# Score and running-maximum matmuls widened to all 128 contraction rows, with the spare rows of the query and key tiles zero-filled

A Trainium2 kernel in raw Bass, reviewed for correctness before it was run.

## The reference

~~~python
import numpy as np
import jax
import jax.numpy as jnp
def _softmax(x, axis=-1):
    return jax.nn.softmax(x, axis=axis)
def _gelu(x):
    return jax.nn.gelu(x, approximate=True)
def _silu(x):
    return jax.nn.silu(x)
def _sigmoid(x):
    return jax.nn.sigmoid(x)
def _layernorm(x, axis=-1, eps=1e-05):
    m = jnp.mean(x, axis=axis, keepdims=True)
    v = jnp.var(x, axis=axis, keepdims=True)
    return (x - m) / jnp.sqrt(v + eps)
def _scatter_add(tgt, idx, src, axis=0):
    return tgt.at[idx].add(src)
def _segment_sum(src, seg, n):
    return jax.ops.segment_sum(src, seg, n)
kernel_name = 'mk_seq_preln_d1_jaxref_r2_cea20f'
def setup_inputs(seed: int=0):
    np.random.seed(seed)
    _w = jnp.asarray
    def _L0_attn_setup():
        import jax, jax.numpy as jnp
        import numpy as np
        import math
        D_MODEL = 512
        N_HEADS = 16
        HEAD_DIM = D_MODEL // N_HEADS
        BAND_RADIUS = 2
        BAND_VAL = 0.1
        def _band_mask(S, dtype):
            i = jnp.arange(S)
            band = (jnp.abs(i[:, None] - i[None, :]) <= BAND_RADIUS).astype(dtype) * BAND_VAL
            return band[None, None, :, :]
        key = jax.random.key(seed)
        ks = jax.random.split(key, 12)
        B, S = (4, 1024)
        scale = 1.0 / math.sqrt(D_MODEL)
        inp = {'x': jax.random.normal(ks[0], (B, S, D_MODEL), dtype=jnp.float32), 'ocr_context': jax.random.normal(ks[1], (B, S, D_MODEL), dtype=jnp.float32), 'Wq': jax.random.normal(ks[2], (D_MODEL, D_MODEL), dtype=jnp.float32) * scale, 'bq': jnp.zeros((D_MODEL,), dtype=jnp.float32), 'Wk': jax.random.normal(ks[3], (D_MODEL, D_MODEL), dtype=jnp.float32) * scale, 'bk': jnp.zeros((D_MODEL,), dtype=jnp.float32), 'Wv': jax.random.normal(ks[4], (D_MODEL, D_MODEL), dtype=jnp.float32) * scale, 'bv': jnp.zeros((D_MODEL,), dtype=jnp.float32), 'Wo': jax.random.normal(ks[5], (D_MODEL, D_MODEL), dtype=jnp.float32) * scale, 'bo': jnp.zeros((D_MODEL,), dtype=jnp.float32), 'ocr_bias': jax.random.normal(ks[6], (D_MODEL,), dtype=jnp.float32)}
        return inp
    _L0_attn_in = _L0_attn_setup()
    def _L0_ffn_setup():
        import jax, jax.numpy as jnp
        import numpy as np
        BLOCK_SIZE = 32
        FP6_E2M3_MAX = 7.5
        def _build_fp6_e2m3_grid():
            vals = set()
            for bits in range(64):
                s = bits >> 5 & 1
                e = bits >> 3 & 3
                m = bits & 7
                v = m / 8.0 if e == 0 else (1.0 + m / 8.0) * 2.0 ** (e - 1)
                vals.add(-v if s else v)
            return np.array(sorted(vals), dtype=np.float32)
        _GRID = jnp.asarray(_build_fp6_e2m3_grid())
        def _nearest_on_grid(x, grid):
            idx = jnp.clip(jnp.searchsorted(grid, x), 0, grid.shape[0] - 1)
            idx_lo = jnp.maximum(idx - 1, 0)
            v_hi = grid[idx]
            v_lo = grid[idx_lo]
            return jnp.where(jnp.abs(x - v_lo) <= jnp.abs(x - v_hi), v_lo, v_hi)
        def _mx_quantize(t, eps=1e-30):
            rows, K = t.shape
            blocks = t.reshape(rows, K // BLOCK_SIZE, BLOCK_SIZE)
            scales = jnp.maximum(jnp.max(jnp.abs(blocks), axis=-1) / FP6_E2M3_MAX, eps)
            q = _nearest_on_grid(blocks / scales[..., None], _GRID)
            return (q, scales)
        key = jax.random.key(seed)
        k1, k2, k3 = jax.random.split(key, 3)
        x = jax.random.normal(k1, (8, 4096, 512), dtype=jnp.float32)
        weight = jax.random.normal(k2, (512, 512), dtype=jnp.float32) * 0.02
        bias = jax.random.normal(k3, (512,), dtype=jnp.float32) * 0.02
        return {'x': x, 'weight': weight, 'bias': bias}
    _L0_ffn_in = _L0_ffn_setup()
    _d = {'L0_attn_x': _L0_attn_in['x'], 'L0_attn_ocr_context': _L0_attn_in['ocr_context'], 'L0_attn_Wq': _L0_attn_in['Wq'], 'L0_attn_bq': _L0_attn_in['bq'], 'L0_attn_Wk': _L0_attn_in['Wk'], 'L0_attn_bk': _L0_attn_in['bk'], 'L0_attn_Wv': _L0_attn_in['Wv'], 'L0_attn_bv': _L0_attn_in['bv'], 'L0_attn_Wo': _L0_attn_in['Wo'], 'L0_attn_bo': _L0_attn_in['bo'], 'L0_attn_ocr_bias': _L0_attn_in['ocr_bias'], 'L0_ffn_weight': _L0_ffn_in['weight'], 'L0_ffn_bias': _L0_ffn_in['bias']}
    _x0 = _d['L0_attn_x']
    _d['L0_attn_x'] = jax.random.normal(jax.random.fold_in(jax.random.key(seed), 1), (4, 2048, 512), dtype=_x0.dtype)
    del _x0
    return _d
def reference(L0_attn_x, L0_attn_ocr_context, L0_attn_Wq, L0_attn_bq, L0_attn_Wk, L0_attn_bk, L0_attn_Wv, L0_attn_bv, L0_attn_Wo, L0_attn_bo, L0_attn_ocr_bias, L0_ffn_weight, L0_ffn_bias):
    def _L0_attn_ref(x, ocr_context, Wq, bq, Wk, bk, Wv, bv, Wo, bo, ocr_bias):
        import jax, jax.numpy as jnp
        import numpy as np
        import math
        D_MODEL = 512
        N_HEADS = 16
        HEAD_DIM = D_MODEL // N_HEADS
        BAND_RADIUS = 2
        BAND_VAL = 0.1
        def _band_mask(S, dtype):
            i = jnp.arange(S)
            band = (jnp.abs(i[:, None] - i[None, :]) <= BAND_RADIUS).astype(dtype) * BAND_VAL
            return band[None, None, :, :]
        B, S, _ = x.shape
        q = x @ Wq.T + bq + ocr_bias
        k = x @ Wk.T + bk
        v = x @ Wv.T + bv
        q = q.reshape(B, S, N_HEADS, HEAD_DIM).transpose(0, 2, 1, 3)
        k = k.reshape(B, S, N_HEADS, HEAD_DIM).transpose(0, 2, 1, 3)
        v = v.reshape(B, S, N_HEADS, HEAD_DIM).transpose(0, 2, 1, 3)
        scores = jnp.einsum('bhsd,bhtd->bhst', q, k) / math.sqrt(HEAD_DIM)
        scores = scores + _band_mask(S, scores.dtype)
        attn = jax.nn.softmax(scores, axis=-1)
        out = jnp.einsum('bhst,bhtd->bhsd', attn, v)
        out = out.transpose(0, 2, 1, 3).reshape(B, S, D_MODEL)
        return out @ Wo.T + bo
    def _L0_ffn_ref(x, weight, bias):
        import jax, jax.numpy as jnp
        import numpy as np
        BLOCK_SIZE = 32
        FP6_E2M3_MAX = 7.5
        def _build_fp6_e2m3_grid():
            vals = set()
            for bits in range(64):
                s = bits >> 5 & 1
                e = bits >> 3 & 3
                m = bits & 7
                v = m / 8.0 if e == 0 else (1.0 + m / 8.0) * 2.0 ** (e - 1)
                vals.add(-v if s else v)
            return np.array(sorted(vals), dtype=np.float32)
        _GRID = jnp.asarray(_build_fp6_e2m3_grid())
        def _nearest_on_grid(x, grid):
            idx = jnp.clip(jnp.searchsorted(grid, x), 0, grid.shape[0] - 1)
            idx_lo = jnp.maximum(idx - 1, 0)
            v_hi = grid[idx]
            v_lo = grid[idx_lo]
            return jnp.where(jnp.abs(x - v_lo) <= jnp.abs(x - v_hi), v_lo, v_hi)
        def _mx_quantize(t, eps=1e-30):
            rows, K = t.shape
            blocks = t.reshape(rows, K // BLOCK_SIZE, BLOCK_SIZE)
            scales = jnp.maximum(jnp.max(jnp.abs(blocks), axis=-1) / FP6_E2M3_MAX, eps)
            q = _nearest_on_grid(blocks / scales[..., None], _GRID)
            return (q, scales)
        batch_shape = x.shape[:-1]
        in_features = x.shape[-1]
        x2 = x.astype(jnp.float32).reshape(-1, in_features)
        w2 = weight.astype(jnp.float32)
        xq, xs = _mx_quantize(x2)
        wq, ws = _mx_quantize(w2)
        xd = (xq * xs[..., None]).reshape(x2.shape)
        wd = (wq * ws[..., None]).reshape(w2.shape)
        out = xd @ wd.T + bias
        return out.reshape(*batch_shape, -1)
    x = L0_attn_x
    x = x + _L0_attn_ref(_layernorm(x, axis=-1), L0_attn_ocr_context, L0_attn_Wq, L0_attn_bq, L0_attn_Wk, L0_attn_bk, L0_attn_Wv, L0_attn_bv, L0_attn_Wo, L0_attn_bo, L0_attn_ocr_bias)
    x = x + _L0_ffn_ref(_layernorm(x, axis=-1), L0_ffn_weight, L0_ffn_bias)
    return x
_drawn_inputs = setup_inputs
def setup_inputs(seed=0):
    import zlib
    import numpy as np
    out = dict(_drawn_inputs(seed))
    spreads = {'L0_attn_bq': (0.0, 0.753),
     'L0_attn_bk': (0.0, 0.8),
     'L0_attn_bv': (0.0, 0.1),
     'L0_attn_bo': (0.0, 0.1)}
    factors = {'L0_ffn_bias': 3.17}
    for name, (base, spread) in spreads.items():
        noise = np.random.default_rng([zlib.crc32(name.encode()), seed]).standard_normal(out[name].shape)
        drawn = base * np.exp(spread * noise) if base else spread * noise
        out[name] = jnp.asarray(drawn.astype(out[name].dtype))
    for name, factor in factors.items():
        out[name] = (out[name] * factor).astype(out[name].dtype)
    return out
~~~

## The kernel before

This version passed the check below.

Parts that the change does not touch are left out, as marked.

~~~python
import itertools
import math
from contextlib import ExitStack
import concourse.bass as bass
from concourse import mybir
F32 = mybir.dt.float32
F32R = mybir.dt.float32r
FP8 = mybir.dt.float8e4
ALU = mybir.AluOpType
ACT = mybir.ActivationFunctionType
AX = mybir.AxisListType
P = 128
D = 512
KB = D // P
B, S = 4, 2048
CH = 512
TT = CH // P
NCH = B * S // CH
QC = S // CH
HD = 32
HG = 4
NHG = D // (HG * HD)
NG = NHG * B
KT = S // P
SCALE = 1.0 / math.sqrt(HD)
BAND_R, BAND_V = 2, 0.1
EPS = 1e-5
FP6_MAX, QBLK, Q_EPS = 7.5, 32, 1e-30
NB = D // QBLK
NDEN = QC * HG * CH // P
NU = NG * QC
LEAD = 4
ROWS = 3 * HD
RING_M = 4
MAXES = HG * TT * QC
TURN_AFTER = 8
RING_Q = 3
GRID = 64.0
# ... lines 39 to 46 left out
def build(nc, x, wq, wk, wv, wo, bq, bk, bv, bo, ocr_bias, ffn_w, ffn_b, out):
    x_ch = x.rearrange("(c t p) d -> c p t d", t=TT, p=P)
    out_ch = out.rearrange("(c t p) d -> c p t d", t=TT, p=P)
    def dram(name, shape):
        return nc.dram_tensor(name, shape, F32, kind="Internal").ap()
# ... lines 52 to 61 left out
    with ctx:
        def sem(name):
            return ctx.enter_context(nc.semaphore(name))
        ident = ctx.enter_context(nc.sbuf_tensor("ident", [P, P], F32))
        band_f = ctx.enter_context(nc.sbuf_tensor("band_f", [P, P + 2 * BAND_R], F32))
        q_st = ctx.enter_context(nc.sbuf_tensor("q_st", [P, RING_Q, HG, CH], F32R))
        k_even = ctx.enter_context(nc.sbuf_tensor("k_even", [P, QC, HG, CH], F32R))
        part_max = ctx.enter_context(nc.sbuf_tensor("part_max", [P, 2, HG * TT, QC], F32))
        neg_max = ctx.enter_context(nc.sbuf_tensor("neg_max", [P, HG * TT], F32))
        shift = ctx.enter_context(nc.sbuf_tensor("shift", [HG * TT, P], F32R))
# ... lines 72 to 92 left out
LN_STEPS = TT + 6
def project(nc, sem, ident, band_f, stream, stores, x_ch, wq, wk, wv, wo, bq, bk, bv, bo, ocr_bias, ffn_w, ffn_b, out_ch,
# ... lines 95 to 107 left out
    NP = 3 * KB
    RING = 4
    AHEAD = MAXES + HG * LEAD + 1
    TURN_PLACE = MAXES + TURN_AFTER
    def places(c, n):
# ... lines 113 to 115 left out
        return range(ends[i] + count * n // NP, ends[i] + count * (n + 1) // NP)
    def max_of(place):
        at = place - (place > TURN_PLACE)
        return at // MAXES, at % MAXES
    ctx = ExitStack()
    with ctx:
        def sb(name, shape, dt=F32):
            return ctx.enter_context(nc.sbuf_tensor(name, shape, dt))
# ... lines 124 to 133 left out
        bo_row, xb = sb("bo_row", [P, D]), sb("xb", [P, TT, D])
        wo_hi, wo_lo, wd_hi, wd_lo = (k_even[:, i] for i in range(4))
        fw_q, fw_d = v_st[:, 0, :].bitcast(FP8).rearrange("p (t d) -> p t d", t=TT), w_raw[:, 2]
        peak, qs, qr = sb("w_peak", [P, TT, NB]), sb("w_qs", [P, TT, NB]), sb("w_qr", [P, TT, NB])
        fw, wo_raw = w_raw[:, 0], w_raw[:, 1]
        ps_t = ctx.enter_context(nc.psum_tensor("ps_t", [P, KB, CH], F32))
        ps_p = ctx.enter_context(nc.psum_tensor("ps_p", [P, RING, CH], F32))
        block = ctx.enter_context(nc.Block())
        @block.gpsimd
        def _(pool):
            nc.gpsimd.memset(ident[:], 0.0).then_inc(consts, 1)
            nc.gpsimd.memset(band_f[:], math.exp(BAND_V)).then_inc(consts, 1)
            nc.gpsimd.memset(eps[:], EPS).then_inc(consts, 1)
            pool.wait_ge(consts, 3)
            nc.gpsimd.affine_select(out=ident[:], in_=ident[:], compare_op=ALU.not_equal, fill=1.0, base=0,
                                    pattern=[[-1, P]], channel_multiplier=1).then_inc(consts, 1)
            nc.gpsimd.affine_select(out=band_f[:], in_=band_f[:], compare_op=ALU.is_ge, fill=1.0, base=0,
                                    pattern=[[1, P + 2 * BAND_R]], channel_multiplier=-1).then_inc(consts, 1)
            pool.wait_ge(consts, 5)
            nc.gpsimd.affine_select(out=band_f[:], in_=band_f[:], compare_op=ALU.is_ge, fill=1.0, base=2 * BAND_R,
                                    pattern=[[-1, P + 2 * BAND_R]], channel_multiplier=1).then_inc(consts, 1)
            def add_bias(c):
                pool.wait_ge(x_loaded, 16 * c + 16)
                at_least(pool, xb_out, 16 * c)
                nc.gpsimd.tensor_tensor(xb[:], xin[:], bo_row[:].unsqueeze(1).to_broadcast([P, TT, D]),
                                        ALU.add).then_inc(xb_ready, 1)
            pool.wait_ge(bo_loaded, 16)
            pool.wait_ge(xhat_ready, TT)
            add_bias(0)
            add_bias(1)
            pool.wait_ge(wo_hi_done, 1)
            nc.gpsimd.tensor_tensor(wo_lo, wo_raw, f32(wo_hi), ALU.subtract).then_inc(wo_split, 1)
            with pool.Fori(2, 5) as c:
                add_bias(c)
            pool.wait_ge(late_out, 64)
            pool.wait_ge(xb_ready, 5)
            nc.gpsimd.memset(f32(k_even[ROWS:ROWS + 1]), 1.0).then_inc(ones_set, 1)
            pool.wait_ge(ones_set, 1)
            with pool.Fori(5, NCH) as c:
                add_bias(c)
        @block.sync
        def _(sp):
            sp.dma_start(xin[:], x_ch[0]).then_inc(x_loaded, 16)
            for n, w in enumerate((wq, wk, wv)):
                sp.dma_start(w_raw[:, n], w.rearrange("(k p) n -> p k n", p=P)).then_inc(w_loaded[n], 16)
                if n > 0:
                    continue
                for m, b in enumerate((bq, bk, ocr_bias)):
                    sp.dma_start(bias[:, m, :], b).then_inc(b_loaded, 16)
                sp.dma_start(bv_row[:], bv.partition_broadcast(P)).then_inc(b_loaded, 16)
                sp.dma_start(bo_row[:], bo.partition_broadcast(P)).then_inc(bo_loaded, 16)
            def store_xb(c):
                sp.wait_ge(xb_ready, c + 1)
                sp.dma_start(xb_d[c], xb[:]).then_inc(xb_out, 16)
            def load_x(c):
                store_xb(c - 1)
                sp.wait_ge(xhat_ready, TT * c)
                sp.dma_start(xin[:], x_ch[c]).then_inc(x_loaded, 16)
            def load_first(i, r):
                tile, parts, loaded, u = ((k_even, (k_hi_d, k_lo_d, k_hi_d), k_loaded, i) if i < QC else
                                          (q_st, (q_hi_d, q_hi_d, q_lo_d), q_loaded, i - QC))
                sp.dma_start(f32(tile[r * HD:(r + 1) * HD, u]),
                             parts[r][u].rearrange("(h d) t -> d h t", d=HD)).then_inc(loaded[u], 16)
            def chunk(c, more, first=False, second=False, last=False, beside=lambda n: None):
# ... lines 198 to 211 left out
                if last:
                    sp.wait_ge(max_taken, TURN_PLACE + 1)
                    sp.dma_start(f32(q_st[ROWS:ROWS + 1, 0]).rearrange("o h (t q) -> o (h t) q", q=P),
                                 f32(shift[:])).then_inc(shift_loaded, 16)
                sp.wait_ge(bank_free, RING + NP * c + NP)
# ... lines 217 to 227 left out
            load_x(1)
            chunk(0, True, True)
            chunk(1, True, second=True)
            with sp.Fori(2, QC + 1) as c:
                chunk(c, True)
# ... lines 233 to 243 left out
        def _(v):
# ... lines 245 to 261 left out
            def fw_scales():
                v.wait_ge(fw_loaded, 16)
                nc.vector.tensor_reduce(peak[:], blocks(fw), AX.X, ALU.max, apply_absolute_value=True).then_inc(fw_quant, 1)
                v.wait_ge(fw_quant, 1)
                nc.vector.tensor_scalar(qs[:], peak[:], GRID / FP6_MAX, GRID * Q_EPS, ALU.mult, ALU.max).then_inc(fw_quant, 1)
# ... lines 267 to 280 left out
            def take(c, n):
                for place in places(c, n):
                    v.wait_ge(max_scored, place + 1)
                    if place == TURN_PLACE:
                        nc.vector.tensor_copy(shift[:], ps_t[0:HG * TT, place % RING_M, 0:P]).then_inc(max_taken, 1)
                        continue
                    unit, j = max_of(place)
# ... lines 288 to 290 left out
                    if place == MAXES:
                        v.wait_ge(max_taken, MAXES)
                        nc.vector.tensor_reduce(neg_max[:], part_max[:, 0], AX.X, ALU.max, negate=True).then_inc(max_row, 1)
            def chunk(c, more, split_w=lambda n: None, first=False, second=False, take=lambda c, n: None):
                split_w(0)
# ... lines 296 to 336 left out
        def _(act):
# ... lines 338 to 343 left out
            def chunk(c, more, split_w=lambda n: None, first=False, second=False):
                split_w(0)
                for k in range(KB):
                    act.wait_ge(turned, KB * c + k + 1)
                    if k == 0:
                        at_least(act, proj_done, NP * c)
                    nc.scalar.activation(x_hi[:, k, :], ps_t[:, k, :], ACT.Copy).then_inc(xt_hi, 1)
                if first:
                    act.wait_ge(bias_ready, 1)
                for n in range(2 * NHG):
# ... lines 354 to 357 left out
                    if 4 <= n < 4 + KB and second:
                        act.wait_ge(wd_turned, n - 3)
                        nc.scalar.activation(wd_hi[:, n - 4, :], ps_t[:, n - 4, :], ACT.Copy).then_inc(wd_hi_done, 1)
                    act.wait_ge(proj_done, NP * c + n + 1)
                    at_least(act, part_out[n % RING], 64 * c + 32 * (n // RING))
# ... lines 363 to 368 left out
            std_of(0)
            chunk(0, True, split_w, True)
            chunk(1, True, second=True)
            with act.Fori(2, NCH - 1) as c:
                chunk(c, True)
            chunk(NCH - 1, False)
        @block.tensor
        def _(pe):
            def turn(c):
# ... lines 378 to 380 left out
                for k in range(KB):
                    for t in range(TT):
                        last = nc.tensor.transpose(ps_t[:, k, t * P:(t + 1) * P], xhat[:, t, k * P:(k + 1) * P], ident[:])
                    last.then_inc(turned, 1)
            def turn_weights():
                pe.wait_ge(fw_quant, 5)
                for k in range(KB):
                    for t in range(TT):
                        last = nc.tensor.transpose(ps_t[:, k, t * P:(t + 1) * P], fw_d[:, t, k * P:(k + 1) * P], ident[:])
                    last.then_inc(wd_turned, 1)
            def products(c, n):
# ... lines 392 to 394 left out
                for k in range(KB):
                    if n == 0:
                        pe.wait_ge(xt_lo, KB * c + k + 1)
                    if n < 2 * NHG:
                        w, cols = n // NHG, slice(n % NHG * P, n % NHG * P + P)
                        terms = ((w_hi[:, w, k, cols], x_hi[:, k, :]), (w_hi[:, w, k, cols], x_lo[:, k, :]),
                                 (w_lo[:, w, k, cols], x_hi[:, k, :]))
                    else:
                        toks = slice(n % TT * P, n % TT * P + P)
                        terms = ((x_hi[:, k, toks], w_hi[:, 2, k, :]), (x_hi[:, k, toks], w_lo[:, 2, k, :]),
                                 (x_lo[:, k, toks], w_hi[:, 2, k, :]))
                    for j, (lhs, rhs) in enumerate(terms):
                        last = nc.tensor.matmul(ps_p[:, n % RING], lhs, rhs, start=(k == 0 and j == 0),
                                                stop=(k == KB - 1 and j == 2))
                last.then_inc(proj_done, 1)
            def ahead(c, n):
                for place in places(c, n):
                    at_least(pe, max_taken, place - RING_M + 1)
                    if place == TURN_PLACE:
                        pe.wait_ge(max_row, 1)
                        nc.tensor.transpose(ps_t[0:HG * TT, place % RING_M, 0:P], neg_max[:], ident[:]).then_inc(max_scored, 1)
                        continue
                    unit, j = max_of(place)
                    n_, h, t = j // (HG * TT), j // TT % HG, j % TT
                    if j == 0:
                        pe.wait_ge(q_loaded[unit], 48)
                    if unit == 0 and j % (HG * TT) == 0:
                        pe.wait_ge(k_loaded[n_], 48)
                    nc.tensor.matmul(ps_t[:, place % RING_M, :], q_st[0:ROWS, unit, h, t * P:(t + 1) * P],
                                     k_even[0:ROWS, n_, h, :], start=True, stop=True).then_inc(max_scored, 1)
            pe.wait_ge(consts, 6)
            turn(0)
            for n in range(NP):
                products(0, n)
            turn(1)
            for n in range(NP):
                if n == 3:
                    turn_weights()
                products(1, n)
            with pe.Fori(2, NCH - 3) as c:
                turn(c)
                for n in range(NP):
                    products(c, n)
            for c in range(NCH - 3, NCH):
                if c > NCH - 3:
                    pe.wait_ge(max_taken, places(c, 0)[0])
                turn(c)
                for n in range(NP):
                    products(c, n)
                    ahead(c, n)
def attend_and_finish(nc, sem, ident, band_f, stream, stores, q_hi_d, q_lo_d, k_hi_d, k_lo_d, v_d, xb_d, wo_hi_d, wo_lo_d, wd_hi_d,
                      wd_lo_d, o_d, sum_d, rec_d, out_ch):
    ST = NU * KT
    NM = ST // 2
    RING_S = 3
    SLOTS = 6
    PAIRS = KT // 2
    PAIR_RING = 6
    CHAINS = 2
    MERGES = [(PAIRS - 1 - c) // CHAINS for c in range(CHAINS)]
    SUM_AT = 11
    JOIN_AT = 1
    FIRST_OUT = 6
    SUM_AFTER = HG * (SUM_AT + LEAD) + HG // 2
    q_st, k_even, part_max, neg_max, shift, q_loaded, k_loaded, ones_set, max_scored, max_taken, max_row, shift_loaded = stream
    part_out, v_out, late_out, xb_out, bias_out = stores
    v_loaded = [sem(f"v_loaded{i}") for i in range(QC)]
    key_ones = sem("key_ones")
    scored, p_ready, banded, paired = sem("scored"), sem("p_ready"), sem("banded"), sem("paired")
    merged = [sem(f"merged{i}") for i in range(CHAINS)]
    joined = sem("joined")
# ... lines 466 to 480 left out
    QS = TT + 3
# ... lines 482 to 499 left out
    sum_places = {sum_place(unit): unit for unit in range(NU)}
    sums_to = list(itertools.accumulate(int(place in sum_places) for place in range(sum_place(NU - 1) + 1)))
    def max_at(s, m):
        at = HG * (s + KT + LEAD) + m
        return at // MAXES, at % MAXES
    def sum_bank(unit):
        return ps_m[:, sum_place(unit) % RING_M] if unit < NU - 1 else ps_t[:, 0]
    def merges_to(m):
        return MERGES[m % PAIRS % CHAINS] * (m // PAIRS) + m % PAIRS // CHAINS
    ctx = ExitStack()
    with ctx:
        def sb(name, shape, dt=F32):
            return ctx.enter_context(nc.sbuf_tensor(name, shape, dt))
        k_odd = sb("k_odd", [P, QC, HG, CH], F32R)
        k_st = (k_even, k_odd)
        v_sb = sb("v_sb", [P, KT, P])
        p_sb = sb("p_sb", [P, SLOTS, HG, CH])
        pair = sb("pair", [P, PAIR_RING, HG, CH])
# ... lines 518 to 520 left out
        ps_a = ctx.enter_context(nc.psum_tensor("ps_a", [P, KB, CH], F32))
        ps_b = ctx.enter_context(nc.psum_tensor("ps_b", [P, RING_M, CH], F32))
        ps_s, ps_o, ps_m = ps_a[:, 0:RING_S], ps_a[:, RING_S], ps_b
        o_first = sb("o_first", [P, NHG, CH])
        o_hi, o_lo = (k_even[:, 0], q_st[:, 1]), (q_st[:, 2], k_odd[:, 0])
        wo_hi, wo_lo, wd_hi, wd_lo = k_even[:, 2], k_even[:, 3], k_odd[:, 1], k_odd[:, 2]
        t_hi, t_lo = k_odd[:, 3], q_st[:, 0]
        x1 = (p_sb[:, 4], p_sb[:, 5], p_sb[:, 0])
        y, xd, y_q = p_sb[:, 1], p_sb[:, 2], v_sb[:, 0:TT, :].bitcast(FP8)
        res = (pair[:, 2], pair[:, 3])
        def o_rec(c):
            return pair[:, 4] if c > 1 and c % 2 == 0 else f32(k_even[:, 1])
        def o_raw(c):
            return p_sb[:, 3] if c > 1 and c % 2 == 0 else o_first
        eps2 = sb("eps2", [P, 1])
        peak, qs, qr = sb("peak", [P, TT, NB]), sb("qs", [P, TT, NB]), sb("qr", [P, TT, NB])
        stats, mom = sb("stats2", [P, TT, 6]), sb("mom2", [P, 4, TT])
        std, rstd, nmr = sb("std2", [P, TT]), sb("rstd2", [P, TT]), sb("nmr", [P, TT])
        ps_t, ps_r = ps_a, ps_b
        block = ctx.enter_context(nc.Block())
        @block.sync
        def _(sp):
            def load_q(unit):
                i = unit % RING_Q
                for r, part in enumerate((q_hi_d, q_hi_d, q_lo_d)):
                    sp.dma_start(f32(q_st[r * HD:(r + 1) * HD, i]),
                                 part[unit].rearrange("(h d) t -> d h t", d=HD)).then_inc(q_loaded[i], 16)
            def load_k(g, u):
                for r, part in enumerate((k_hi_d, k_lo_d, k_hi_d)):
                    sp.dma_start(f32(k_st[g % 2][r * HD:(r + 1) * HD, u]),
                                 part[QC * g + u].rearrange("(h d) t -> d h t", d=HD)).then_inc(k_loaded[u], 16)
            def load_v(g, u):
                sp.dma_start(v_sb[:, u * TT:(u + 1) * TT, :],
                             v_d[QC * g + u].rearrange("t p d -> p t d")).then_inc(v_loaded[u], 16)
            def put_shift(unit):
                sp.wait_ge(max_taken, turn_no(unit) + 1)
                sp.dma_start(f32(q_st[ROWS:ROWS + 1, unit % RING_Q]).rearrange("o h (t q) -> o (h t) q", q=P),
                             f32(shift[:])).then_inc(shift_loaded, 16)
            def store_o(unit):
                sp.wait_ge(o_copied, unit + 1)
                sp.dma_start(o_d[unit], o_st[:]).then_inc(o_out, 16)
            def store_sum(unit):
                sp.wait_ge(sum_copied, unit + 1)
                sp.dma_start(sum_d[unit], sum_st[::HD, :]).then_inc(sum_out, 16)
            def load_den(g):
                sp.wait_ge(sum_out, 16 * QC * (g + 1))
                sp.dma_start(den[:], keys_of(sum_d, g)).then_inc(den_loaded, 16)
            def store_rec(g):
                sp.wait_ge(den_inverted, g + 1)
# ... lines 570 to 599 left out
            for unit in range(NU + 1):
                g, u = unit // QC, unit % QC
                for kt in range(KT):
                    s = KT * unit + kt
                    if unit > 0:
                        if kt == SUM_AT + 1 and unit < NU:
# ... lines 606 to 614 left out
                    if 0 < g and u == 0 and kt == 3:
                        sp.wait_ge(pv_done, KT * unit)
                        load_v(g, QC - 1)
                    if g + 1 < NG:
                        if kt in (5, 8) and u < 2:
                            sp.wait_ge(scored, HG * KT * QC * g)
                            load_k(g + 1, 2 * u + (kt == 8))
                        if u == QC - 1 and kt in (7, 11, 15):
                            n = (kt - 7) // 4
                            sp.wait_ge(pv_done, KT * unit + TT * (n + 1))
                            load_v(g + 1, n)
                    if 0 < unit < NU - 2 and kt == 1:
                        sp.wait_ge(scored, HG * KT * unit)
                        load_q(unit + 2)
                    if kt == KT - 2 and unit + 1 < NU:
                        put_shift(unit + 1)
                    if unit == NU - QC and kt == 6:
                        sp.wait_ge(scored, HG * KT * QC * (NG - 1))
                        sp.dma_start(f32(wo_hi), wo_hi_d).then_inc(wo_in[0], 16)
                    if unit == NU - QC and kt == 11:
# ... lines 635 to 641 left out
                    if unit == NU - 1 and kt == 5:
                        load_o(1)
                    if unit == NU - 1 and kt == KT - 1:
                        sp.wait_ge(pv_done, ST - 4)
                        sp.wait_ge(paired, NM - 2)
                        load_xb(0)
            load_xb(1)
            sp.wait_ge(scored, HG * ST)
            sp.dma_start(f32(wd_hi), wd_hi_d).then_inc(wd_in, 16)
            sp.dma_start(f32(wd_lo), wd_lo_d).then_inc(wd_in, 16)
# ... lines 652 to 662 left out
                    load_den(NG - 1)
                if c == 3:
                    store_rec(NG - 1)
            for i in range(2):
                sp.wait_ge(out_done[i], 16 * (NCH // 2))
            sp.wait_ge(o_out, 16 * NU)
            sp.wait_ge(sum_out, 16 * NU)
            sp.wait_ge(rec_out, 16 * NG)
        @block.tensor
        def _(pe):
            def free_bank(place):
                old = place - RING_M
                if old in sum_places:
                    pe.wait_ge(sum_copied, sum_places[old] + 1)
                else:
                    at_least(pe, max_taken, old + 1 - sums_to[max(old, 0)])
                return place % RING_M
            def maximum(unit, j):
                g, u = unit // QC, unit % QC
                n, h, t = j // (HG * TT), j // TT % HG, j % TT
                if j == 0:
                    pe.wait_ge(q_loaded[unit % RING_Q], 48 * (unit // RING_Q + 1))
                if u == 0 and j % (HG * TT) == 0:
                    pe.wait_ge(k_loaded[n], 48 * (g + 1))
                bank = free_bank(max_place(unit, j))
                nc.tensor.matmul(ps_m[:, bank, :], q_st[0:ROWS, unit % RING_Q, h, t * P:(t + 1) * P],
                                 k_st[g % 2][0:ROWS, n, h, :], start=True, stop=True).then_inc(max_scored, 1)
            def turn(unit):
                bank = free_bank(turn_place(unit))
                pe.wait_ge(max_row, unit + 1)
                nc.tensor.transpose(ps_m[0:HG * TT, bank, 0:P], neg_max[:], ident[:]).then_inc(max_scored, 1)
            def ahead(unit, j):
                if unit < NU:
                    maximum(unit, j)
                if j == TURN_AFTER - 1 and unit <= NU:
                    turn(unit - 1)
            def score(s, h):
                unit, kt = s // KT, s % KT
                if h == 0 and s == KT * QC:
                    pe.wait_ge(ones_set, 2)
                if h == 0 and kt == 0:
                    pe.wait_ge(shift_loaded, 16 * (unit + 1))
                at_least(pe, p_ready, HG * s + h - RING_S + 1)
                nc.tensor.matmul(ps_s[:, (HG * s + h) % RING_S, :],
                                 k_st[unit // QC % 2][0:ROWS + 1, kt // TT, h, kt % TT * P:(kt % TT + 1) * P],
                                 q_st[0:ROWS + 1, unit % RING_Q, h, :], start=True, stop=True).then_inc(scored, 1)
            def weigh(s):
                unit, kt = s // KT, s % KT
                if kt == 0:
                    at_least(pe, o_copied, unit)
                if unit % QC == 0 and kt % TT == 0:
                    pe.wait_ge(v_loaded[kt // TT], 16 * (unit // QC + 1))
                pe.wait_ge(p_ready, HG * (s + 1))
                if near(s):
                    pe.wait_ge(banded, bands_to[s])
                for h in range(HG):
                    last = nc.tensor.matmul(ps_a[h * HD:(h + 1) * HD, RING_S, :], v_sb[:, kt, h * HD:(h + 1) * HD],
                                            p_sb[:, s % SLOTS, h, :], start=(kt == 0), stop=(kt == KT - 1))
                last.then_inc(pv_done, 1)
            def add_keys(unit):
                if unit == 0:
                    pe.wait_ge(key_ones, 1)
                if unit < NU - 1:
                    free_bank(sum_place(unit))
                pe.wait_ge(joined, 16 * (unit + 1))
                for h in range(HG):
                    last = nc.tensor.matmul(sum_bank(unit)[h * HD:(h + 1) * HD, :], ones[:],
                                            pair[:, (PAIRS * (unit + 1) - 1) % PAIR_RING, h, :], start=True, stop=True)
                last.then_inc(sum_done, 1)
            def burst(s):
                if 3 <= s < ST + 3:
                    weigh(s - 3)
                    weigh(s - 2)
                if s >= KT and s % KT == SUM_AT:
                    add_keys(s // KT - 1)
            def out_part(c, t, k):
                if t == 0:
# ... lines 740 to 743 left out
                for j, (lhs, rhs) in enumerate(terms):
                    if c == 0 and t == 0 and k == 0 and j != 1:
                        pe.wait_ge(wo_in[j // 2], 16)
                    last = nc.tensor.matmul(ps_r[:, t, :], lhs, rhs, start=(k == 0 and j == 0),
                                            stop=(k == NHG - 1 and j == 2))
                if k == NHG - 1:
                    last.then_inc(out_projected, 1)
            def between_scores(kt, h):
# ... lines 752 to 754 left out
                if k == 0:
                    pe.wait_ge(max_taken, turn_no(NU - 1) + 1)
                    if t == sum_place(NU - 2) % RING_M:
                        pe.wait_ge(sum_copied, NU - 1)
                out_part(0, t, k)
# ... lines 760 to 816 left out
        def _(act):
            def copy_o(unit):
                act.wait_ge(pv_done, KT * (unit + 1))
                at_least(act, o_out, 16 * unit)
                nc.scalar.activation(o_st[:], ps_o, ACT.Copy).then_inc(o_copied, 1)
# ... lines 822 to 825 left out
            def high(c):
                for k in range(KB):
                    act.wait_ge(turned2, KB * c + k + 1)
                    if k == 0:
                        at_least(act, ffn_done, TT * c)
                    nc.scalar.activation(t_hi[:, k, :], ps_t[:, k, :], ACT.Copy).then_inc(t_hi_done, 1)
            def normalise(c):
                act.wait_ge(ln2_steps, LN_STEPS * c + LN_STEPS)
# ... lines 834 to 844 left out
            for s in range(ST):
# ... lines 846 to 849 left out
                for h in range(HG):
                    if h == HG // 2 and unit > 0:
                        if kt == 1:
                            copy_o(unit - 1)
                        if kt == SUM_AT:
                            copy_sum(unit - 1)
                    act.wait_ge(scored, HG * s + h + 1)
                    nc.scalar.activation(p_sb[:, s % SLOTS, h, :], ps_s[:, (HG * s + h) % RING_S, :], ACT.Exp,
                                         scale=SCALE).then_inc(p_ready, 1)
# ... lines 859 to 875 left out
        def _(v):
            def take(unit, j):
                n, col = j // (HG * TT), j % (HG * TT)
                v.wait_ge(max_scored, max_no(unit, j) + 1)
                nc.vector.tensor_reduce(part_max[:, unit % 2, col, n:n + 1], ps_m[:, max_place(unit, j) % RING_M, :],
                                        AX.X, ALU.max).then_inc(max_taken, 1)
            def rows(unit):
                v.wait_ge(max_taken, max_no(unit, MAXES - 1) + 1)
                nc.vector.tensor_reduce(neg_max[:], part_max[:, unit % 2], AX.X, ALU.max, negate=True).then_inc(max_row, 1)
            def turn(unit):
                v.wait_ge(max_scored, turn_no(unit) + 1)
                at_least(v, shift_loaded, 16 * unit)
                nc.vector.tensor_copy(shift[:], ps_m[0:HG * TT, turn_place(unit) % RING_M, 0:P]).then_inc(max_taken, 1)
            def ahead(unit, j):
                if unit < NU:
# ... lines 891 to 907 left out
            def quantise(c, between):
                b3 = [P, TT, NB, QBLK]
                for t in range(TT):
                    v.wait_ge(y_ready, TT * c + t + 1)
                    nc.vector.tensor_reduce(peak[:, t, :], y[:, t, :].rearrange("p (b k) -> p b k", k=QBLK), AX.X,
                                            ALU.max, apply_absolute_value=True).then_inc(quant, 1)
                between(0)
                v.wait_ge(quant, QS * c + TT)
# ... lines 916 to 971 left out
            for m in range(NM):
                for s in (2 * m, 2 * m + 1):
                    for h in range(HG):
                        ahead(*max_at(s, h))
                        if h == 1 and s % 2 == 0 and s > 0:
                            spread_band(s - 2)
                            spread_band(s - 1)
                    if s == KT * (NU - 1) - 2:
                        scale_o(0)
                    if s >= KT * (NU - 1):
                        last_unit(s % KT)
                if m % (QC * PAIRS) == PAIRS + 1 and m > 2 * PAIRS:
                    invert(m // (QC * PAIRS) - 1)
# ... lines 985 to 987 left out
            norm_factors(0)
            quantise(0, lambda j: None)
            for n in range(CHAINS):
                v.wait_ge(merged[n], 16 * MERGES[n] * NU)
            for c in range(NCH):
                if c + 1 < NCH:
                    residual(c + 1, (0, 1))
                low(c)
                if c + 1 < NCH:
                    residual(c + 1, (2, 3))
                    norm_factors(c + 1)
                    quantise(c + 1, lambda j: [last_sum(c, t) for t in ((0,), (1, 2), (3,))[j]])
                else:
                    for t in range(TT):
                        last_sum(c, t)
                if c == 2:
                    invert(NG - 1)
        @block.gpsimd
        def _(pool):
            nc.gpsimd.memset(eps2[:], EPS).then_inc(consts2, 1)
            pool.wait_ge(consts2, 1)
            nc.gpsimd.memset(f32(k_odd[ROWS:ROWS + 1]), 1.0).then_inc(ones_set, 1)
            pool.wait_ge(ones_set, 2)
            def join(unit):
                m = PAIRS * (unit + 1) - 1
                for n in range(CHAINS):
                    pool.wait_ge(merged[n], 16 * MERGES[n] * (unit + 1))
                pool.dma_start(pair[:, m % PAIR_RING], pair[:, (m - 1) % PAIR_RING], accum_op=ALU.add).then_inc(joined, 16)
            for m in range(NM):
                s = 2 * m
                pool.wait_ge(p_ready, HG * (s + 2))
                if near(s) or near(s + 1):
                    pool.wait_ge(banded, bands_to[s + 1])
                n, old = m % PAIRS, m - PAIR_RING
                if old >= 0 and old % PAIRS < PAIRS - CHAINS:
                    pool.wait_ge(merged[old % PAIRS % CHAINS], 16 * merges_to(old + CHAINS))
                elif old >= 0 and old % PAIRS == PAIRS - CHAINS:
                    pool.wait_ge(joined, 16 * (old // PAIRS + 1))
                elif old >= 0:
                    pool.wait_ge(sum_done, old // PAIRS + 1)
                nc.gpsimd.tensor_tensor(pair[:, m % PAIR_RING], p_sb[:, s % SLOTS], p_sb[:, (s + 1) % SLOTS],
                                        ALU.add).then_inc(paired, 1)
                if n >= CHAINS:
                    at_least(pool, merged[n % CHAINS], 16 * (merges_to(m) - 1))
                    pool.wait_ge(paired, m + 1)
                    pool.dma_start(pair[:, m % PAIR_RING], pair[:, (m - CHAINS) % PAIR_RING],
                                   accum_op=ALU.add).then_inc(merged[n % CHAINS], 16)
                if n == JOIN_AT and m > PAIRS:
                    join(m // PAIRS - 1)
            join(NU - 1)
            def store(c):
                if c == 0:
                    pool.wait_ge(bias_out, 16 * NCH)
                pool.wait_ge(res_ready, TT * c + TT)
                pool.dma_start(out_ch[c], res[c % 2], accum_op=ALU.add).then_inc(out_done[c % 2], 16)
            for c in range(2, NCH):
                b = c % 2
                if c == 2:
                    pool.wait_ge(o_split, 2 * NHG)
                pool.wait_ge(o_in[b], 16 * (c // 2 + 1))
                pool.wait_ge(rec_in[b], 16 * NHG * (c // 2 + 1))
                for g in range(NHG):
                    nc.gpsimd.tensor_tensor(o_raw(c)[:, g, :], o_raw(c)[:, g, :], o_rec(c)[:, g, :],
                                            ALU.mult).then_inc(o_scaled, 1)
                for g in range(NHG):
                    pool.wait_ge(o_high, NHG * c + g + 1)
                    nc.gpsimd.tensor_tensor(o_lo[b][:, g, :], o_raw(c)[:, g, :], f32(o_hi[b][:, g, :]),
                                            ALU.subtract).then_inc(o_split, 1)
                if c > 2:
# ... lines 1057 to 1059 left out
def kernel(L0_attn_x, L0_attn_ocr_context, L0_attn_Wq, L0_attn_bq, L0_attn_Wk, L0_attn_bk, L0_attn_Wv,
# ... lines 1061 to 1075 left out
    aps = {n: nc.dram_tensor(f"in_{n}", a.shape, mybir.dt.from_np(a.dtype), kind="ExternalInput").ap()
           for n, a in layout.items()}
    out = nc.dram_tensor("out_y", (B * S, D), F32, kind="ExternalOutput").ap()
# ... lines 1079 to 1082 left out
~~~

## The change

The maximum and score matmuls contracted over 96 and 97 partitions; they now contract over all 128. Rows 97 to 127 of the query and key tiles are set to zero once and row 96 of the keys holds ones, so the extra rows add nothing. Row 96 of a query slot is zero while the maxima of its unit are taken and then receives the shift. When a slot is reloaded, a small DMA copies the zero row 97 back over row 96, and `q_loaded` counts it. The rows of `k_odd` are filled slot by slot inside the Pool loop of the second phase.

~~~diff
--- before.py
+++ after.py
@@ -166,10 +166,13 @@
             with pool.Fori(2, 5) as c:
                 add_bias(c)
             pool.wait_ge(late_out, 64)
             pool.wait_ge(xb_ready, 5)
+            nc.gpsimd.memset(f32(q_st[ROWS:P]), 0.0).then_inc(ones_set, 1)
+            nc.gpsimd.memset(f32(k_even[ROWS:P]), 0.0).then_inc(ones_set, 1)
+            pool.wait_ge(ones_set, 2)
             nc.gpsimd.memset(f32(k_even[ROWS:ROWS + 1]), 1.0).then_inc(ones_set, 1)
-            pool.wait_ge(ones_set, 1)
+            pool.wait_ge(ones_set, 3)
             with pool.Fori(5, NCH) as c:
                 add_bias(c)
         @block.sync
         def _(sp):
@@ -415,14 +418,16 @@
                         nc.tensor.transpose(ps_t[0:HG * TT, place % RING_M, 0:P], neg_max[:], ident[:]).then_inc(max_scored, 1)
                         continue
                     unit, j = max_of(place)
                     n_, h, t = j // (HG * TT), j // TT % HG, j % TT
+                    if place == 0:
+                        pe.wait_ge(ones_set, 3)
                     if j == 0:
                         pe.wait_ge(q_loaded[unit], 48)
                     if unit == 0 and j % (HG * TT) == 0:
                         pe.wait_ge(k_loaded[n_], 48)
-                    nc.tensor.matmul(ps_t[:, place % RING_M, :], q_st[0:ROWS, unit, h, t * P:(t + 1) * P],
-                                     k_even[0:ROWS, n_, h, :], start=True, stop=True).then_inc(max_scored, 1)
+                    nc.tensor.matmul(ps_t[:, place % RING_M, :], q_st[:, unit, h, t * P:(t + 1) * P],
+                                     k_even[:, n_, h, :], start=True, stop=True).then_inc(max_scored, 1)
             pe.wait_ge(consts, 6)
             turn(0)
             for n in range(NP):
                 products(0, n)
@@ -544,8 +549,10 @@
                 i = unit % RING_Q
                 for r, part in enumerate((q_hi_d, q_hi_d, q_lo_d)):
                     sp.dma_start(f32(q_st[r * HD:(r + 1) * HD, i]),
                                  part[unit].rearrange("(h d) t -> d h t", d=HD)).then_inc(q_loaded[i], 16)
+                if unit >= RING_Q:
+                    sp.dma_start(f32(q_st[ROWS:ROWS + 1, i]), f32(q_st[ROWS + 1:ROWS + 2, i])).then_inc(q_loaded[i], 16)
             def load_k(g, u):
                 for r, part in enumerate((k_hi_d, k_lo_d, k_hi_d)):
                     sp.dma_start(f32(k_st[g % 2][r * HD:(r + 1) * HD, u]),
                                  part[QC * g + u].rearrange("(h d) t -> d h t", d=HD)).then_inc(k_loaded[u], 16)
@@ -680,14 +687,16 @@
             def maximum(unit, j):
                 g, u = unit // QC, unit % QC
                 n, h, t = j // (HG * TT), j // TT % HG, j % TT
                 if j == 0:
-                    pe.wait_ge(q_loaded[unit % RING_Q], 48 * (unit // RING_Q + 1))
+                    pe.wait_ge(q_loaded[unit % RING_Q], 48 + 64 * (unit // RING_Q))
                 if u == 0 and j % (HG * TT) == 0:
+                    if g == 1:
+                        pe.wait_ge(ones_set, 3 + 2 * (n + 1))
                     pe.wait_ge(k_loaded[n], 48 * (g + 1))
                 bank = free_bank(max_place(unit, j))
-                nc.tensor.matmul(ps_m[:, bank, :], q_st[0:ROWS, unit % RING_Q, h, t * P:(t + 1) * P],
-                                 k_st[g % 2][0:ROWS, n, h, :], start=True, stop=True).then_inc(max_scored, 1)
+                nc.tensor.matmul(ps_m[:, bank, :], q_st[:, unit % RING_Q, h, t * P:(t + 1) * P],
+                                 k_st[g % 2][:, n, h, :], start=True, stop=True).then_inc(max_scored, 1)
             def turn(unit):
                 bank = free_bank(turn_place(unit))
                 pe.wait_ge(max_row, unit + 1)
                 nc.tensor.transpose(ps_m[0:HG * TT, bank, 0:P], neg_max[:], ident[:]).then_inc(max_scored, 1)
@@ -697,16 +706,14 @@
                 if j == TURN_AFTER - 1 and unit <= NU:
                     turn(unit - 1)
             def score(s, h):
                 unit, kt = s // KT, s % KT
-                if h == 0 and s == KT * QC:
-                    pe.wait_ge(ones_set, 2)
                 if h == 0 and kt == 0:
                     pe.wait_ge(shift_loaded, 16 * (unit + 1))
                 at_least(pe, p_ready, HG * s + h - RING_S + 1)
                 nc.tensor.matmul(ps_s[:, (HG * s + h) % RING_S, :],
-                                 k_st[unit // QC % 2][0:ROWS + 1, kt // TT, h, kt % TT * P:(kt % TT + 1) * P],
-                                 q_st[0:ROWS + 1, unit % RING_Q, h, :], start=True, stop=True).then_inc(scored, 1)
+                                 k_st[unit // QC % 2][:, kt // TT, h, kt % TT * P:(kt % TT + 1) * P],
+                                 q_st[:, unit % RING_Q, h, :], start=True, stop=True).then_inc(scored, 1)
             def weigh(s):
                 unit, kt = s // KT, s % KT
                 if kt == 0:
                     at_least(pe, o_copied, unit)
@@ -1005,10 +1012,13 @@
         @block.gpsimd
         def _(pool):
             nc.gpsimd.memset(eps2[:], EPS).then_inc(consts2, 1)
             pool.wait_ge(consts2, 1)
-            nc.gpsimd.memset(f32(k_odd[ROWS:ROWS + 1]), 1.0).then_inc(ones_set, 1)
-            pool.wait_ge(ones_set, 2)
+            def odd_rows(n):
+                nc.gpsimd.memset(f32(k_odd[ROWS:P, n]), 0.0).then_inc(ones_set, 1)
+                pool.wait_ge(ones_set, 3 + 2 * n + 1)
+                nc.gpsimd.memset(f32(k_odd[ROWS:ROWS + 1, n]), 1.0).then_inc(ones_set, 1)
+                pool.wait_ge(ones_set, 3 + 2 * n + 2)
             def join(unit):
                 m = PAIRS * (unit + 1) - 1
                 for n in range(CHAINS):
                     pool.wait_ge(merged[n], 16 * MERGES[n] * (unit + 1))
@@ -1031,8 +1041,10 @@
                     at_least(pool, merged[n % CHAINS], 16 * (merges_to(m) - 1))
                     pool.wait_ge(paired, m + 1)
                     pool.dma_start(pair[:, m % PAIR_RING], pair[:, (m - CHAINS) % PAIR_RING],
                                    accum_op=ALU.add).then_inc(merged[n % CHAINS], 16)
+                if m in (3, 5, 9, 13):
+                    odd_rows((3, 5, 9, 13).index(m))
                 if n == JOIN_AT and m > PAIRS:
                     join(m // PAIRS - 1)
             join(NU - 1)
             def store(c):
~~~

## The check

The check is the build for the chip, then a run in the instruction-level simulator with its race detector on. The run must end, and the outputs must be finite and agree with the reference within bounds. The ways it can end:

A. it passes
B. a data race: two accesses to the same memory (SBUF, PSUM or DRAM) that nothing orders, a PSUM bank conflict among them
C. a semaphore race: a wait that different increments can meet, or an increment or clear that is not ordered with a wait and can change what the wait sees
D. deadlock or hang: instructions wait on each other for ever, whether the build finds the cycle, the simulator stops, or the run times out
E. NaN or inf turns up in an output or on the way
F. wrong values: finite, but they differ from the reference by more than the check allows
G. a read of memory that was never written or still holds another tile's data, or an access out of bounds
H. the build refuses the kernel: no space, an operand or instruction that the hardware rules do not allow, or a check of the builder such as low-precision accumulation
I. the chip stops the program with an error

## The review, before the run

**Row 96 of `q_st` (largest risk).** The maximum matmul now reads this row against a key row of ones, so a stale shift would spoil the maximum.
- Units 0 to 2 get zero from `memset(f32(q_st[ROWS:P]), 0.0)`, which spans all three slots.
- `put_shift(unit)` waits for `turn_no(unit) + 1`. The turn follows `max_row`, which follows all 64 maxima of that unit. The phase-one shift DMA likewise waits for `TURN_PLACE + 1` = 73, after the 64 maxima of unit 0.
- Reloads are `load_q(unit + 2)` for unit ≥ 1, so every unit from 3 on takes the `unit >= RING_Q` branch and clears row 96.
- Before the clear, SP waits `scored >= HG * KT * unit`. All scores of unit-1, the previous owner of the slot, are then done. Those scores waited on `shift_loaded`, so the old shift write has also landed.
- The clear reads row 97, which only the phase-one memset writes before the tail. It writes a partition that the three loads to rows 0 to 95 do not touch.

**`q_loaded` counts.** The first fill of a slot gives 3 × 16 = 48, and each later fill gives 4 × 16 = 64. The wait is `48 + 64 * (unit // RING_Q)`: unit 2 needs 48, unit 3 needs 112, unit 63 needs 1392. Each equals the full sum issued so far, so no partial set of DMAs can meet it. Phase one still waits for 48.

**`ones_set` counts.** Phase one makes three Pool increments, with a wait for 2 before the ones are written over the zeros. PE waits for 3 at place 0, before its first read of either tile. `odd_rows(n)` raises the count to 4+2n and then 5+2n. PE waits `3 + 2 * (n + 1)` = 5+2n. All increments come from Pool in program order.

**Removed wait in `score`.** Group 1 scores begin at s = 64. The group 1 maxima start at s = 44, and slots 1, 2 and 3 start at s = 48, 52 and 56. PE has therefore passed the wait for 11 before any score reads `k_odd`. Later odd groups find the rows intact, because `load_k` writes only rows 0 to 95.

**Deadlock.** Pool reaches m = 3, 5, 9 and 13 after steps 7, 11, 19 and 27, well before PE asks at s = 44 to 56. `odd_rows` waits only on its own memsets. At m = 13 the existing `sum_done` wait needs `add_keys(0)` at s = 27, as before. The phase-one memsets precede chunk 5 on Pool and PE needs them at chunk 13, so there is no cycle.

**Reuse of `k_even`.** It stages the four split weights in phase one. The wider memset sits behind `wait_ge(late_out, 64)`, the guard the old row-96 memset already had. The staged tiles fill all partitions, so the extra rows bring no new hazard.

**Reuse of `k_odd`.** Its memsets now run later on Pool than the old one did, so any ordering against phase-one traffic still holds.

**Tail aliases.** `o_hi`, `o_lo`, `t_lo`, `wo_hi` and the rest are full-partition tiles. Their writers already had to follow matmuls reading rows 0 to 96 of the same slots; widening those reads needs no new edge.

**Uninitialised rows.** All slots of `q_st` and `k_even` are covered on rows 96 to 127, and each `k_odd` slot is covered before its first maximum. No NaN rows remain.

**Operands and numerics.** Partition start 96 with 32 rows is legal, and K = 128 is the array's full height. The `f32(...)` views match those already used for the ones row and the loads. The added products are 0·0, or 0·1 in row 96 of the maximum, so values are unchanged.

**Least trusted place.** The waits directly in front of the memset of `q_st[ROWS:P]` are `late_out` and `xb_ready`. If an omitted phase-one line used `q_st` as scratch, that could race. The visible aliases use `v_st`, `w_raw` and `k_even`, never `q_st`. An omitted `q_loaded` wait with the old counts is the other unseen risk.

Chances: A 0.88, B 0.04, C 0.01, D 0.02, E 0.01, F 0.02, G 0.01, H 0.01, I 0.00.

Forecast: A

## The result

The version failed with a data race.

~~~text
RaceCondition: Serialization hazard (Pool instruction with Q7 core 6 writing SBUF partitions 96-111 then Pool instruction with Q7 core 0 writing SBUF partitions 96-111): the earlier instruction is Pool instruction #52 and engine Pool is only synchronized with Pool instructions through #49 when the current instruction issues; two Q7 cores both reading, or both writing, the same 16 SBUF partitions at the same time can corrupt data and hang the Pool engine (seen on trn2 hardware). Make the Pool engine wait for the earlier instruction's completion before it issues the current one.
Earlier instruction:
I-50045 :  PL TensorTensor wait:S[merged1]>=32 out=[dt.float32@pair_set+6144:[[12288, 128], [1, 2048]]] in=[dt.float32@p_sb_set:[[12288, 128], [1, 2048]], dt.float32@p_sb_set+2048:[[12288, 128], [1, 2048]]] op=AluOpType.add  update:S[paired]++1
Current instruction:
I-50046 :  PL Memset out=[dt.float32@k_odd_set+790528:[[8192, 32], [1, 2048]]] mode=Const constant=0  update:S[ones_set]++1
~~~

## The repair

A later version passed the same check. Against the failing version:

~~~diff
--- before.py
+++ after.py
@@ -1037,18 +1037,19 @@
                     pool.wait_ge(sum_done, old // PAIRS + 1)
                 nc.gpsimd.tensor_tensor(pair[:, m % PAIR_RING], p_sb[:, s % SLOTS], p_sb[:, (s + 1) % SLOTS],
                                         ALU.add).then_inc(paired, 1)
                 if n >= CHAINS:
                     at_least(pool, merged[n % CHAINS], 16 * (merges_to(m) - 1))
                     pool.wait_ge(paired, m + 1)
                     pool.dma_start(pair[:, m % PAIR_RING], pair[:, (m - CHAINS) % PAIR_RING],
                                    accum_op=ALU.add).then_inc(merged[n % CHAINS], 16)
                 if m in (3, 5, 9, 13):
+                    pool.wait_ge(paired, m + 1)
                     odd_rows((3, 5, 9, 13).index(m))
                 if n == JOIN_AT and m > PAIRS:
                     join(m // PAIRS - 1)
             join(NU - 1)
             def store(c):
                 if c == 0:
                     pool.wait_ge(bias_out, 16 * NCH)
                 pool.wait_ge(res_ready, TT * c + TT)
                 pool.dma_start(out_ch[c], res[c % 2], accum_op=ALU.add).then_inc(out_done[c % 2], 16)
~~~

## Why

**Which trip.** The message can be placed in the code by arithmetic.
- `pair` is `[P, PAIR_RING, HG, CH]`, so a row has 6 × 4 × 512 = 12288 elements and one ring entry has 2048. The earlier instruction writes at offset 6144, which is entry 3.
- The current instruction writes `k_odd_set+790528` with a row of 8192. Partition 96 starts at 96 × 8192 = 786432, and the remaining 4096 is slot 2. That is the first memset of `odd_rows(2)`, which `(3, 5, 9, 13).index(m)` calls at m = 9.
- m = 9 gives `m % PAIR_RING` = 3, and s = 18 reads `p_sb` slots 0 and 1, as printed. Its ring wait is `merged[1]` for `16 * merges_to(5)` = 32, also as printed.

**The missing order.** `odd_rows` begins with a memset and has no wait in front of it. Whether the preceding addition has completed depends on which trip makes the call. Pool's only wait on that addition before the memset is `pool.wait_ge(paired, m + 1)`, and it stands inside `if n >= CHAINS:`. PAIRS is 8 and CHAINS is 2:
- m = 3, n = 3: the wait is executed.
- m = 5, n = 5: executed.
- m = 9, n = 1: skipped.
- m = 13, n = 5: executed.

At m = 9 Pool therefore issues the addition and then at once the memset of `k_odd[ROWS:P, n]`. The last wait on `paired` before that is trip 7's, for 8. It covers neither trip 8's addition nor trip 9's. The `merged1` wait printed on the addition concerns older DMAs, those of trips 3 and 5.

**Why this is a race.** The two instructions share no bytes: one writes `pair`, the other `k_odd`. They share partitions. The addition spans 128 partitions, and the message puts partitions 96–111 of it on Q7 core 6. The memset covers 32 partitions from 96, and the message puts partitions 96–111 of it on core 0. The page "GPSIMD Engine Reference" says that each core starts the next Pool instruction as soon as its own share of the last is done. Core 0 can thus begin the memset while core 6 is still writing the sum into those partitions.

**Before the change.** The `k_odd` ones row was set ahead of the loop, between `pool.wait_ge(consts2, 1)` and `pool.wait_ge(ones_set, 2)`. No Pool instruction of that block was outstanding on either side. The move into the loop kept a wait on the far side, at the end of `odd_rows`, but at m = 9 none on the near side.

**The repair.** It is one line, `pool.wait_ge(paired, m + 1)` before `odd_rows(...)`. In the code shown, `paired` is raised only by this loop's additions, once per trip. At m = 9 the wait for 10 therefore covers the additions of trips 0 to 9. It repeats a wait already made at m = 3, 5 and 13, so it adds ordering only at m = 9. It is a cure: the memset really waits for the addition's completion. The repaired version passes, so the rest of the change, including the widened matmuls, the clearing of row 96 and the new counts, stands under this check.

**Not settled.** The message says Pool was synchronized through #49 and that the addition is #52. How Pool's DMA starts enter that numbering is not shown. Moving the call from m = 9 to a trip between 5 and 13 with n ≥ 2 should also remove the fault; not run.

## On a chip

It may do harm on a chip: the tool's message says that two Q7 cores writing the same 16 partitions at once can corrupt data and hang the Pool engine, and that this was seen on trn2 hardware. The page "GPSIMD Engine Reference" supports the mechanism, that consecutive Pool instructions do not order the cores against each other, but the harm it records as measured is a stale read, and it gives partitions 96–111 to core 6 in every instruction, so that the memset puts them on core 0 rests on the message alone. Whether these two instructions would overlap in time on a chip is not shown.

## The review in hindsight

The review missed the fault. The line that came nearest to it is under Deadlock: "`odd_rows` waits only on its own memsets." That is true and right for deadlock, and it also points at the fault. The sentence was used only to rule out a cycle, and nobody asked which Pool instruction runs just before the first memset.

The paragraph on `k_odd` ordered the memsets only "against phase-one traffic". It asked about the tensor's own earlier uses and not about the Pool instructions next to the memsets.

Two things in the code pointed to it. The first is `n` for the four trips: 3, 5, 1, 5. Only m = 9 fails `n >= CHAINS` and so skips `wait_ge(paired, m + 1)`. The second is the old code, which waited on `consts2` before its row-96 memset and on `ones_set` after it, although the `eps2` memset before it touches another tensor.

The least trusted place named was the phase-one memset of `q_st`. Of the two groups of new memsets, that is the guarded one: `pool.wait_ge(xb_ready, 5)` stands before it and `pool.wait_ge(ones_set, 3)` after it. The counts of `q_loaded` and `ones_set` and the clearing of row 96 agree with the passing repair.

## What to carry to other kernels

On GpSimd, look for hazards by partition as well as by byte: a full-height instruction and one that starts at partition 96 can put different Q7 cores on the same partitions, even in different tensors. When a Pool instruction with a different partition span is moved into a stream of others, check for a completion wait on both sides of it. If the wait before it stands inside a condition, evaluate that condition for every trip that makes the call.
